# A change to a kernel

A Trainium2 kernel in raw Bass. Each change is traced through the code before it is run; then its result is given, and at the end why.

## The inputs

From the reference program:

~~~python
kernel_name = 'mk_gnn_preln_d1_gnn_r64_b75b6d'
_drawn_inputs = setup_inputs
def setup_inputs(seed: int=0):
    np.random.seed(seed)
    _w = jnp.asarray
    def _rec_inputs():
        import jax
        import jax.numpy as jnp
        _gk = jax.random.key(seed)
        x = -0.000202 + 1 * jax.random.normal(jax.random.fold_in(_gk, 1), (100000, 128), jnp.float32)
        src = jax.random.randint(jax.random.fold_in(_gk, 2), (50000,), 0, 100000, jnp.int32)
        dst = jax.random.randint(jax.random.fold_in(_gk, 3), (50000,), 0, 100000, jnp.int32)
        _o = jnp.argsort(dst, stable=True)
        src = src[_o]
        dst = dst[_o]
        edge_type_4 = jax.random.randint(jax.random.fold_in(_gk, 12), (50000,), 0, 4, jnp.int32)
        return (x, src, dst, edge_type_4)
    x, src, dst, edge_type_4 = _rec_inputs()
    def _L0_gnn_setup():
        import jax, jax.numpy as jnp
        import numpy as np
        N_NODES = 50000
        N_EDGES = 10000
        HIDDEN = 128
        EDGE_TYPES = 4
        key = jax.random.key(seed)
        ks = jax.random.split(key, 12)
        H, T = (HIDDEN, EDGE_TYPES)
        s1 = 1.0 / np.sqrt(2 * H)
        s2 = 1.0 / np.sqrt(H)
        return {'x': jax.random.normal(ks[0], (N_NODES, H), dtype=jnp.float32), 'edge_index': jax.random.randint(ks[1], (2, N_EDGES), 0, N_NODES, dtype=jnp.int64), 'edge_type': jax.random.randint(ks[2], (N_EDGES,), 0, T, dtype=jnp.int64), 'W1': jax.random.uniform(ks[3], (T, 2 * H, H), jnp.float32, -s1, s1), 'b1': jax.random.uniform(ks[4], (T, H), jnp.float32, -s1, s1), 'W2': jax.random.uniform(ks[5], (T, H, H), jnp.float32, -s2, s2), 'b2': jax.random.uniform(ks[6], (T, H), jnp.float32, -s2, s2), 'W_ih': jax.random.uniform(ks[7], (3 * H, H), jnp.float32, -s2, s2), 'W_hh': jax.random.uniform(ks[8], (3 * H, H), jnp.float32, -s2, s2), 'b_ih': jax.random.uniform(ks[9], (3 * H,), jnp.float32, -s2, s2), 'b_hh': jax.random.uniform(ks[10], (3 * H,), jnp.float32, -s2, s2)}
    _L0_gnn_all = _L0_gnn_setup()
    _L0_gnn_in = {k: v for k, v in _L0_gnn_all.items() if k in ('W1', 'b1', 'W2', 'b2', 'W_ih', 'W_hh', 'b_ih', 'b_hh')}
    del _L0_gnn_all
    return {'x': x, 'src': src, 'dst': dst, 'edge_type_4': edge_type_4, 'L0_gnn_W1': _L0_gnn_in['W1'], 'L0_gnn_b1': _L0_gnn_in['b1'], 'L0_gnn_W2': _L0_gnn_in['W2'], 'L0_gnn_b2': _L0_gnn_in['b2'], 'L0_gnn_W_ih': _L0_gnn_in['W_ih'], 'L0_gnn_W_hh': _L0_gnn_in['W_hh'], 'L0_gnn_b_ih': _L0_gnn_in['b_ih'], 'L0_gnn_b_hh': _L0_gnn_in['b_hh']}
def setup_inputs(seed=0):
    import zlib
    import numpy as np
    out = dict(_drawn_inputs(seed))
    spreads = {}
    factors = {'L0_gnn_b1': 27.024, 'L0_gnn_b2': 6.062, 'L0_gnn_b_hh': 4.909, 'L0_gnn_b_ih': 2.683}
    for name, (base, spread) in spreads.items():
        noise = np.random.default_rng([zlib.crc32(name.encode()), seed]).standard_normal(out[name].shape)
        drawn = base * np.exp(spread * noise) if base else spread * noise
        out[name] = jnp.asarray(drawn.astype(out[name].dtype))
    for name, factor in factors.items():
        out[name] = (out[name] * factor).astype(out[name].dtype)
    return out
~~~

## The kernel

This version passes the check below. Parts that the changes do not touch are left out, as marked.

~~~python
from contextlib import ExitStack
import concourse.bass as bass
from concourse import mybir
F32 = mybir.dt.float32
F32R = mybir.dt.float32r
I32 = mybir.dt.int32
ALU = mybir.AluOpType
ACT = mybir.ActivationFunctionType
AX_X = mybir.AxisListType.X
P = 128
D = 128
TYPES = 4
TILES = 4
GROUP = TILES * P
HALF = GROUP // 2
WIN = 64
EPS = 1e-5
RSQRT_SEED = 0x5F3759DF
CAP_TILES = 102
CAP = CAP_TILES * P
# ... lines 21 to 24 left out
UNROLL = 8
# ... lines 26 to 29 left out
PIECES = (32, 16, 8)
FIRST_PIECES = (26, 13)
LONGEST = PIECES[0]
# ... lines 33 to 35 left out
PICK_OPS = 22
# ... lines 37 to 43 left out
def pieces_of(k):
    return FIRST_PIECES if k == 0 else PIECES
# ... lines 46 to 63 left out
def gnn_layer(nc, x, edge_rows, dst_cols, dst_flat, types, W1, b1, W2, b2, WihT, WhhT, b_ih, b_hh, out):
    NODES = x.shape[0]
    NG = groups_of(NODES)
    EG = edge_rows.shape[1]
    ECOLS = EG * TILES
    EROWS = ECOLS * P
    SEGMENTS = -(-ECOLS // P)
    BOUNDS = 2 * NG
    BP = BOUNDS // 4
# ... lines 73 to 77 left out
    DENSE = TYPES * CAP
# ... lines 79 to 84 left out
    with ctx:
        def sb(name, shape, dt=F32):
            return ctx.enter_context(nc.sbuf_tensor(name, shape, dt))
        def sem(name):
            return ctx.enter_context(nc.semaphore(name))
        iota_i = sb("iota_i", [P, HALF], I32)
        iota = sb("iota", [P, HALF])
        part_i = sb("part_i", [P, 1], I32)
        part = sb("part", [P, 1])
        ident = sb("ident", [P, P])
# ... lines 95 to 113 left out
        row_is = sb("row_is", [P, 2])
        records = sb("records", [P, ECOLS, 2], I32)
        dst_i = sb("dst_i", [P, ECOLS], I32)
# ... lines 117 to 123 stand in the diff
        rank_i = sb("rank_i", [P, 4], I32)
        ranked = sb("ranked", [P, 4, TYPES + 1])
        count = sb("count", [P, 4, TYPES])
        starts_f = sb("starts_f", [P, 4, TYPES])
        starts_i = sb("starts_i", [P, 16], I32)
        starts_two = sb("starts_two", [BP, 2, 16], I32)
        starts = sb("starts_row", [1, 4 * BOUNDS], I32)
        limit_i = sb("limit_i", [P, 16], I32)
# ... lines 132 to 135 left out
        general = sb("general", [1, 1], I32)
# ... lines 137 to 175 left out
        type_rows = borrow(n_t[:], 0, GROUP).bitcast(I32).rearrange("p (k c) -> p k c", k=TILES)
        type_rows_f = borrow(n_t[:], GROUP, GROUP).rearrange("p (k c) -> p k c", k=TILES)
        edge_cols = borrow(n_n[:], 0, 2 * ECOLS).bitcast(I32).rearrange("p (g k) -> p g k", k=2 * TILES)
# ... lines 179 to 185 left out
        found_f = n_n[:].rearrange("p r w -> p (r w)").rearrange("p (b k c) -> p b k c", b=4, k=2)
        smaller = borrow(n_zc[:], 0, 4 * P).rearrange("p (b c) -> p b c", b=4)
        mine = borrow(n_zc[:], 4 * P, 4 * P).rearrange("p (b c) -> p b c", b=4)
# ... lines 189 to 193 left out
        ends = n_d[:].rearrange("p r w -> p (r w)").bitcast(I32).rearrange("p (k e c) -> p k e c", k=SEGMENTS, e=2)
        keys = borrow(n_out[:], 0, 2 * SEGMENTS * P).bitcast(I32).rearrange("p (k s c) -> p k s c", k=SEGMENTS, s=2)
        masks = n_sel[:].rearrange("p r k w -> p (r k w)").rearrange("p (k t c) -> p k t c", k=SEGMENTS, t=TYPES)
        pick_in = borrow(n_h[:], 0, 2 * P).rearrange("p (s c) -> p s c", s=2)
        tops, heights = (borrow(n_h[:], at * P, 2 * LONGEST).rearrange("p (s n) -> p s n", s=2) for at in (2, 3))
        forward, levels = (borrow(n_h[:], at * P, 2 * LONGEST).bitcast(I32).rearrange("p (s n) -> p s n", s=2)
                           for at in (4, 5))
        key_rise = borrow(n_h[:], 6 * P, P)
        key_level = borrow(n_h[:], 7 * P, P).bitcast(I32)
        early = e_msg[:].rearrange("p r t w -> p (r t w)")[:, UNROLL // 2 * 520:].bitcast(F32)
        picks_0 = early[:, 0:4 * P].bitcast(I32).rearrange("p (t s w) -> p t s w", t=TYPES, s=2)
        real, kind_rows = early[:, 6 * P:7 * P], early[:, 7 * P:8 * P]
# ... lines 206 to 211 stand in the diff
        list_base_i = spare_i[:, SEGMENTS * ROW_COLS:SEGMENTS * ROW_COLS + TYPES]
        list_base = spare[:, SEGMENTS * ROW_COLS:SEGMENTS * ROW_COLS + TYPES]
        first_row = rows_work[:, 0:TYPES]
        over = rows_work[:, TYPES:TYPES + len(PIECES) * TYPES].rearrange("p (z t) -> p z t", z=len(PIECES))
# ... lines 216 to 226 stand in the diff
        g_r = borrow(n_e[:], 0, 4 * D).rearrange("p (k d) -> p k d", k=4)
        g_msg = borrow(n_e[:], 4 * D, D)
        g_spread = borrow(n_e[:], 5 * D, D)
# ... lines 230 to 235 left out
        g_idx = sb("g_idx", [P, 3], I32)
# ... lines 237 to 245 left out
        bank = [ctx.enter_context(nc.psum_tensor(f"bank{b}", [P, GROUP], F32)) for b in range(8)]
        BT, BA, BRZ, BHN, BIN, BE0, BE1 = (0, 1), 2, 3, 4, 5, 6, 7
        hidden_part = slice(0, 2 * P)
        message_part = slice(2 * P, 4 * P)
# ... lines 250 to 255 stand in the diff
        s_split = sem("s_split")
        s_prep = sem("s_prep")
        s_passed = sem("s_passed")
# ... lines 259 to 261 left out
        s_src = sem("s_src")
        s_src_turned = sem("s_src_turned")
        s_counted = sem("s_counted")
        s_based = sem("s_based")
        s_rowed = sem("s_rowed")
        s_pick = sem("s_pick")
# ... lines 268 to 310 left out
        l_listed = [[sem(f"l_listed{k}_{pair_}") for pair_ in range(2)] for k in range(SEGMENTS)]
# ... lines 312 to 355 left out
        NODE_TILES = NG * TILES
# ... lines 357 to 359 left out
        CHECK_STEP = 14
        block = ctx.enter_context(nc.Block())
        TAIL = NODES - (NG - 1) * GROUP
        parts = [(k, min(P, TAIL - k * P)) for k in range(TILES) if TAIL > k * P]
        def unit_rows(table, q, pair_):
            two = table[2 * pair_ * CAP:2 * (pair_ + 1) * CAP, :].rearrange("(t c) w -> c t w", t=2)
# ... lines 366 to 379 stand in the diff
                load_segment(k)
            sp.dma_start(dst_i[:], dst_cols).then_inc(s_dst, 16)
            sp.dma_start(ends_types[:, 0, :], dst_flat[0:EROWS].rearrange("(c p) -> c p", p=P)).then_inc(s_table, 16)
            sp.dma_start(ends_types[:, 1, :], types[0, :].rearrange("(c p) -> c p", p=P)).then_inc(s_table, 16)
            sp.wait_ge(s_spread, 1)
            sp.dma_start(lists[0:TYPES * CAP, :].rearrange("(p c) k -> p (c k)", p=P), spread_rows).then_inc(s_padded, 16)
# ... lines 386 to 392 left out
            sp.dma_start(b2_two[:], b2.rearrange("(a t) o -> a (t o)", a=1).to_broadcast([P, TYPES * D])
                         ).then_inc(s_weights, 16)
            def load_rows(q, m):
# ... lines 396 to 402 stand in the diff
            for n in range(2):
                sp.dma_start(pairs[:, n, :], dst_flat[n:n + EROWS].rearrange("(p c) -> p c", p=P)
                             ).then_inc(s_pairs, 16)
            def starts_and_general(i):
# ... lines 407 to 413 left out
                    sp.dma_start(starts[:], starts_dram[0:4 * BOUNDS].rearrange("(a n) -> a n", a=1)
                                 ).then_inc(s_starts, 16)
                if i == GENERAL_STEP:
# ... lines 417 to 424 stand in the diff
                            sp.dma_start(node_sums[bass.ds(n * P, P), :], g_zero).then_inc(g_cleared, 16)
                        sp.dma_start(node_sums[NG * GROUP:NG * GROUP + P, :], g_zero).then_inc(g_cleared, 16)
                        sp.wait_ge(g_scattered, 16 * ECOLS)
# ... lines 428 to 436 left out
            def step(i, m):
# ... lines 438 to 445 left out
                if isinstance(i, int) and i == LIST_HEAD - 1:
                    for k in range(segment_of(q) + 1, SEGMENTS):
                        for pair_ in range(2):
                            wait_listed(k, pair_)
# ... lines 450 to 479 left out
        def _(pool):
# ... lines 481 to 503 left out
            def wait_half(h):
                job, side = h // 2, h % 2
                pool.wait_ge(s_pick, PICK_OPS * (job + 1))
                pool.wait_ge(s_rowed, 1 if job < TYPES else SEGMENTS)
# ... lines 508 to 551 left out
            def relative_tags(g, m):
# ... lines 553 to 560 left out
                G.tensor_tensor(n_rel[:, s % 2, :].rearrange("p (h k) -> p h k", h=2),
                                n_win[:, s, :, TAG].bitcast(F32).rearrange("p (h k) -> p h k", h=2),
                                base[:, bass.ds(2 * g, 2)].unsqueeze(2).to_broadcast([P, 2, 2]), ALU.add).then_inc(n_reled, 1)
            def half_of(i):
# ... lines 565 to 571 stand in the diff
                    pool.wait_ge(l_loaded[m % UNROLL], uses(i, m % UNROLL, UNROLL, 16))
                    if due(i - 7):
                        pool.wait_ge(e_normed, i - 7)
# ... lines 575 to 598 left out
        def _(dve):
            V = nc.vector
            chain = [0]
            def link(ins):
                chain[0] += 1
# ... lines 604 to 609 stand in the diff
                V.memset(turn_mask[:], 0)
                V.memset(odd[:], 0.0)
                V.memset(bn[:], 0.0)
                V.memset(ones128[:], 1.0)
                dve.wait_ge(s_iota, 1)
                link(V.tensor_copy(part[:], part_i[:]))
                link(V.tensor_copy(iota[:], iota_i[:]))
                V.tensor_scalar(above_r[:], iota[:, 0:P], part[:], None, ALU.is_gt)
                V.tensor_copy(ones_r[:], ones128[:])
                V.tensor_scalar(value_mask[:], part_i[:], 0.0, float((1 << VALUE_BITS) - 1), ALU.mult, ALU.add)
                V.tensor_scalar(level_mask[:], part_i[:], 0.0, float(SPAN << VALUE_BITS), ALU.mult, ALU.add)
                V.tensor_copy(spare_rows, spare_rows_i)
                V.tensor_copy(list_base, list_base_i)
                link(V.tensor_scalar(ident[:], iota[:, 0:P], part[:], None, ALU.is_equal))
# ... lines 624 to 642 stand in the diff
                link(V.tensor_copy(last_f[rows, k:k + 1], ends[rows, k, 1, P - 1:P]))
                V.tensor_scalar(far_end[rows, k:k + 1], first_f[rows, k:k + 1], float(SPAN), None, ALU.add)
                link(V.tensor_scalar(key_top[rows, k:k + 1], first_f[rows, k:k + 1],
                                     float(SPAN + (KEY_ONE >> VALUE_BITS)), float(1 << VALUE_BITS), ALU.add, ALU.mult))
                link(V.tensor_scalar(key_rise[rows, :], ends[rows, k, 1, :], -float(1 << VALUE_BITS), key_top[rows, k:k + 1],
# ... lines 648 to 654 stand in the diff
                                     turn_mask[rows, 1:2].to_broadcast([seg_rows[k], P]), ALU.bitwise_xor))
            def row_segment(k):
                rows = slice(0, seg_rows[k])
                n = seg_rows[k]
                dve.wait_ge(s_based, k + 1)
                link(V.scalar_tensor_tensor(out=found_here[rows, :], in0=bank[2][rows, k * TYPES:(k + 1) * TYPES],
                                            scalar=float(max(P * (k * P // TILES - MARGIN), 0)),
                                            in1=counted[rows, k, 0:TYPES], op0=ALU.is_ge, op1=ALU.mult))
                V.tensor_tensor(first_row[rows, :], bank[2][rows, k * TYPES:(k + 1) * TYPES], list_base[rows, :], ALU.add)
                for z, size in enumerate(pieces_of(k)):
                    ins = V.tensor_scalar(over[rows, z, :], found_here[rows, :], float(size), None, ALU.is_ge)
                link(ins)
                for z, size in enumerate(pieces_of(k)):
                    V.scalar_tensor_tensor(out=chosen[rows, z, :], in0=found_here[rows, :], scalar=float(2 * size),
                                           in1=over[rows, z, :], op0=ALU.is_le if z == 0 else ALU.is_lt, op1=ALU.mult)
                    V.scalar_tensor_tensor(out=target[rows, z, 1, :], in0=found_here[rows, :], scalar=-float(size),
                                           in1=first_row[rows, :], op0=ALU.add, op1=ALU.add)
# ... lines 672 to 682 stand in the diff
                out = (picks_0[rows, t] if k == 0 else picks[rows, job - TYPES]).rearrange("p s (n e) -> p s n e", e=2)
                def after(n):
                    dve.wait_ge(s_pick, PICK_OPS * job + n)
                V.tensor_tensor(pick_in[rows], keys[rows, k].bitcast(F32),
                                masks[rows, k, t, :].bitcast(F32).unsqueeze(1).to_broadcast([seg_rows[k], 2, P]), ALU.mult
                                ).then_inc(s_pick, 1)
                after(1)
                for n in range(LONGEST // 8):
                    cols = slice(8 * n, 8 * n + 8)
                    for side in range(2):
                        if n:
                            after(4 * n - 2 + side)
                            V.match_replace(out=pick_in[rows, side, :], in_to_replace=tops[rows, side, 8 * n - 8:8 * n],
                                            in_values=pick_in[rows, side, :], imm_value=0.0).then_inc(s_pick, 1)
                    for side in range(2):
                        if n:
                            after(4 * n + side)
                        V.max(out=tops[rows, side, cols], in_=pick_in[rows, side, :]).then_inc(s_pick, 1)
                after(15)
                V.tensor_tensor(forward[rows], tops[rows].bitcast(I32),
                                turn_mask[rows].unsqueeze(2).to_broadcast([seg_rows[k], 2, LONGEST]), ALU.bitwise_xor
                                ).then_inc(s_pick, 1)
                after(16)
                V.tensor_tensor(levels[rows], forward[rows],
                                level_mask[rows].unsqueeze(2).to_broadcast([seg_rows[k], 2, LONGEST]), ALU.bitwise_and
                                ).then_inc(s_pick, 1)
                for side in range(2):
                    turned = forward[rows, side, ::-1] if side else forward[rows, side, :]
                    V.tensor_tensor(out[:, side, :, 0], turned, value_mask[rows].to_broadcast([seg_rows[k], LONGEST]),
                                    ALU.bitwise_and).then_inc(s_pick, 1)
                after(17)
                V.tensor_scalar(heights[rows], levels[rows], -1.0 / (1 << VALUE_BITS), far_end[rows, k:k + 1], ALU.mult, ALU.add
                                ).then_inc(s_pick, 1)
                after(20)
# ... lines 717 to 733 stand in the diff
                V.tensor_copy(type_cols, bank[0][:, 0:ECOLS]).then_inc(g_type_rows, 1)
                dve.wait_ge(g_type_rows, 2)
                for t in range(TYPES):
                    V.tensor_scalar(place, type_cols, float(t), None, ALU.is_equal).then_inc(g_type_rows, 1)
                    dve.wait_ge(g_type_rows, 3 + 2 * t)
                    V.scalar_tensor_tensor(out=is_type[:, t, :], in0=dst_f[:], scalar=float(NODES), in1=place,
                                           op0=ALU.is_lt, op1=ALU.mult).then_inc(g_type_rows, 1)
                    dve.wait_ge(g_type_rows, 4 + 2 * t)
            def prepare_weights():
                dve.wait_ge(s_weights, 16 * N_WEIGHTS)
                dve.wait_ge(s_split, N_SPLITS)
                V.tensor_tensor(whh_lo[:], whh[:], whh_hi[:].bitcast(F32), ALU.subtract)
                V.tensor_tensor(wih_lo[:], wih[:], wih_hi[:].bitcast(F32), ALU.subtract)
# ... lines 747 to 750 left out
                V.scalar_tensor_tensor(out=b2_rows[:], in0=b2_lo[:].bitcast(F32), scalar=row_is[:, 1:2],
                                       in1=b2_parts[:], op0=ALU.mult, op1=ALU.add).then_inc(s_edges_ready, 1)
                link(V.tensor_tensor(bsum[:], bih[:], bhh[:], ALU.add))
                V.tensor_scalar(bneg[:], bsum[:], -1.0, None, ALU.mult).then_inc(s_gates_ready, 1)
                V.tensor_scalar(base[:], base_i[:], -1.0, None, ALU.mult).then_inc(s_bases, 1)
            def rank_bounds():
                V.tensor_copy(bound[:], bound_i[:])
                link(V.tensor_copy(bound_line, bound_line_i))
                for k in range(SEGMENTS):
                    rows = slice(0, seg_rows[k])
                    ins = V.tensor_scalar(passed[rows, k, :], bound_line[rows, :], last_f[rows, k:k + 1], None, ALU.is_gt)
                ins.then_inc(s_passed, 1)
            def take_ranks():
                dve.wait_ge(s_ranked, 1)
                link(V.tensor_copy(ranked[:], bank[3][:, 0:4 * (TYPES + 1)].rearrange("p (b t) -> p b t", b=4)))
                V.tensor_scalar(rank_i[:], ranked[:, :, TYPES], float(ECOLS - 1), None, ALU.min).then_inc(s_rank_i, 1)
            def list_totals():
                link(V.tensor_copy(listed[:], bank[3][:, 64:64 + SEGMENTS * TYPES].rearrange("p (k t) -> p k t", k=SEGMENTS)))
                for k in range(1, SEGMENTS):
# ... lines 770 to 783 stand in the diff
                link(V.tensor_tensor(descends, pairs[:, 0, :], pairs[:, 1, :], ALU.is_gt))
                V.tensor_reduce(odd[:, 0:1], descends, AX_X, ALU.add)
                list_totals()
                sizes = sized[:].rearrange("p (k t) -> p k t", k=SEGMENTS)
                for k in range(SEGMENTS - 1):
                    link(V.tensor_scalar(short[:, k, :], listed[:, SEGMENTS - 1, :],
                                         float(P * ((k + 1) * P // TILES - MARGIN)), None, ALU.min))
                link(V.tensor_tensor(short[:], listed[:, 0:SEGMENTS - 1, :], short[:], ALU.is_lt))
                V.tensor_reduce(odd[:, 1:2], short[:].rearrange("p k t -> p (k t)"), AX_X, ALU.add)
                V.tensor_scalar(sizes[:, 0, :], counted[:, 0, 0:TYPES], float(2 * FIRST_PIECES[0]), None, ALU.is_gt)
                link(V.tensor_scalar(sizes[:, 1:, :], counted[:, 1:, 0:TYPES], float(2 * LONGEST), None, ALU.is_gt))
                link(V.tensor_reduce(odd[:, 5:6], sized[:], AX_X, ALU.add))
                V.scalar_tensor_tensor(out=sizes[:, 0, :], in0=counted[:, 0, 0:TYPES], scalar=float(FIRST_PIECES[-1]),
# ... lines 797 to 814 left out
                for t in range(TYPES):
                    ins = V.scalar_tensor_tensor(out=late[0:BP, :, t], in0=limits[0:BP, :, t], scalar=float(t * CAP),
# ... lines 817 to 819 left out
                V.tensor_reduce(odd_sum[:], odd[:], AX_X, ALU.add).then_inc(s_odd, 1)
                dve.wait_ge(s_odd_summed, 1)
                V.tensor_scalar(general[:], bank[BT[0]][0:1, 0:1], 0.5, None, ALU.is_gt).then_inc(s_general, 1)
            def general_sums():
                dve.wait_ge(s_general, 1)
                with dve.If(dve.value_load(general[:], min_val=0, max_val=1) > 0):
                    type_edges()
                    V.memset(g_zero, 0.0).then_inc(g_blank, 1)
                    with dve.Fori(0, ECOLS) as c:
# ... lines 829 to 832 left out
                        V.tensor_copy(g_idx[:, 2:3], dst_i[:, bass.ds(c, 1)]).then_inc(g_indexed, 1)
# ... lines 834 to 838 left out
                        V.tensor_scalar(g_spread, ones128[:], g_dst[:], None, ALU.mult).then_inc(g_spreaded, 1)
# ... lines 840 to 844 left out
                        V.scalar_tensor_tensor(out=g_shift[:], in0=g_mv[:, :, 0], scalar=-1.0, in1=g_rstd[:],
                                               op0=ALU.mult, op1=ALU.mult).then_inc(g_ops, 1)
# ... lines 847 to 855 left out
                        for t in range(TYPES):
                            ins = V.tensor_scalar(g_r[:, t, :], bank[1][:, t * D:(t + 1) * D], b1_cols[:, t:t + 1], 0.0,
                                                  ALU.add, ALU.max)
                        ins.then_inc(g_relued, 1)
                        dve.wait_ge(g_messaged, 4 * c + 1)
                        V.tensor_scalar(g_msg, bank[2][:, 0:D], g_types[:, 0:1], None, ALU.mult).then_inc(g_messaged, 1)
                        for t in range(1, TYPES):
                            dve.wait_ge(g_messaged, 4 * c + 1 + t)
                            ins = V.scalar_tensor_tensor(out=g_msg, in0=bank[2][:, t * D:(t + 1) * D],
                                                         scalar=g_types[:, t:t + 1], in1=g_msg,
                                                         op0=ALU.mult, op1=ALU.add)
                            if t < TYPES - 1:
                                ins.then_inc(g_messaged, 1)
                            else:
                                ins.then_inc(g_ops, 1)
                        dve.wait_ge(g_across, c + 1)
                        V.tensor_scalar(g_same, bank[3][:, 0:D], g_dst[:], None, ALU.is_equal).then_inc(g_samed, 1)
# ... lines 873 to 875 left out
                    V.tensor_copy(g_tag[:], part[:]).then_inc(g_blank, 1)
                    dve.wait_ge(g_blank, 2)
                    with dve.Fori(0, NODE_TILES) as n:
# ... lines 879 to 882 left out
                        V.tensor_scalar(g_tag[:], g_tag[:], float(P), None, ALU.add).then_inc(g_blank, 1)
                        dve.wait_ge(g_blank, 2 * n + 4)
                        V.tensor_tensor(g_row_out[:, D:2 * D].bitcast(F32R), g_row_in, g_row_out[:, 0:D],
                                        ALU.subtract).then_inc(g_split, 1)
                    dve.wait_ge(s_starts, 16)
                    windows = starts[:].rearrange("p (b t) -> p b t", t=TYPES)
                    for t in range(TYPES):
                        ins = V.tensor_scalar(windows[:, :, t], base_i[0:1, :], DENSE + t * WIN, None, ALU.add)
                    ins.then_inc(g_starts, 1)
# ... lines 892 to 900 left out
            def node_stats(g, m, batch_m):
                s, r, slot = m % UNROLL, batch_m % 4, batch_m % UNROLL // 4
                tail = isinstance(g, int) and g == NG - 1
                dve.wait_ge(n_loaded[s], uses(g, s, UNROLL, 16) + (16 * (len(parts) - 1) if tail else 0))
# ... lines 905 to 908 left out
            def newton(first, n, slot):
                dve.wait_ge(ln_ops, first * (LN_ROOTS // 4) + n + 1)
                old, new = ((root, root2), (root2, root), (root, rstd[:, slot, :]))[n // 4]
                if n % 4 == 0:
                    ins = V.tensor_tensor(root_t[:], old[:], old[:], ALU.mult)
                elif n % 4 == 1:
                    ins = V.tensor_tensor(root_u[:], root_t[:], half_var[:], ALU.mult)
                elif n % 4 == 2:
                    ins = V.tensor_scalar(root_t[:], root_u[:], -1.0, 1.5, ALU.mult, ALU.add)
                elif n < 11:
                    ins = V.tensor_tensor(new[:], root_t[:], old[:], ALU.mult)
                else:
# ... lines 921 to 924 left out
                    V.tensor_tensor(new, root_t[:], old[:], ALU.mult).then_inc(ln_rooted, 4)
                    return
                ins.then_inc(ln_ops, 1)
            def ln_part(i, m, place):
# ... lines 929 to 939 left out
                elif (third, place) == (0, 7):
                    dve.wait_ge(ln_vared, first + 4)
                    V.tensor_scalar(root[:].bitcast(I32), half_var[:].bitcast(I32), -0.5, float(RSQRT_SEED - (1 << 22)),
                                    ALU.mult, ALU.add).then_inc(ln_ops, 1)
# ... lines 944 to 949 left out
                elif (third, place) == (2, 3):
                    dve.wait_ge(ln_rooted, first + 4)
                    V.scalar_tensor_tensor(out=shift[:, slot, :], in0=bn[:, slot, :, 1], scalar=-1.0, in1=rstd[:, slot, :],
                                           op0=ALU.mult, op1=ALU.mult).then_inc(ln_shifted, 4)
            def low_half(i, m):
                q, s = i - 10, (m - 10) % UNROLL
                if within(q, UNITS):
                    dve.wait_ge(e_high, q + 1)
                    V.tensor_tensor(e_msg[:, s, :, D:2 * D],
                                    bank[BE1][:, message_part].rearrange("p (t d) -> p t d", t=2),
                                    e_msg[:, s, :, 0:D].bitcast(F32), ALU.subtract).then_inc(e_low, 1)
            def step(i, m):
                g, s = i - LAG - 2, (m - LAG - 2) % 4
                if within(g, NG):
# ... lines 964 to 966 left out
                    V.tensor_tensor(n_out[:, s, :], n_xh[:, s, :], bank[BHN][:], ALU.subtract).then_inc(n_outed, 1)
# ... lines 968 to 972 left out
                if within(g, NG):
# ... lines 974 to 976 left out
                    for k in range(4):
                        ins = V.tensor_scalar(n_sel[:, s % 2, k, :], iota[:], n_rel[:, s % 2, k:k + 1], None, ALU.is_equal)
                    ins.then_inc(n_seled, 1)
# ... lines 980 to 984 left out
                if within(g, NG):
# ... lines 986 to 989 left out
                    V.scalar_tensor_tensor(out=bank[BIN][:], in0=bank[BHN][:], scalar=bhh[:, 2:3], in1=n_r[:, s, :],
                                           op0=ALU.add, op1=ALU.mult).then_inc(n_ted, 1)
# ... lines 992 to 997 left out
                if within(g, NG):
                    dve.wait_ge(n_hhi, g + 1)
                    V.tensor_tensor(n_h_lo[:, s % 2, :], bank[BT[s % 2]][:], n_h_hi[:, s % 2, :].bitcast(F32),
                                    ALU.subtract).then_inc(n_hlo, 1)
                ln_part(i, m, 4)
                if within(g, NG):
                    dve.wait_ge(n_ahi, g + 1)
                    V.tensor_tensor(n_a_lo[:, s % 2, :], bank[BA][:], n_a_hi[:, s % 2, :].bitcast(F32),
                                    ALU.subtract).then_inc(n_alo, 1)
# ... lines 1007 to 1019 left out
                if within(g, NG):
                    dve.wait_ge(n_ned, g + 1)
                    V.tensor_tensor(n_d[:, s, :], bank[BT[s]][:], n_n[:, s, :], ALU.subtract).then_inc(n_ded, 1)
                ln_part(i, m, 6)
                if within(g, NG):
                    dve.wait_ge(n_zed, g + 1)
                    dve.wait_ge(n_ded, g + 1)
                    if due(g - 1):
                        dve.wait_ge(n_back, g - 1)
# ... lines 1029 to 1035 stand in the diff
                        row_segment(k)
                for job in jobs_of(i):
                    pick_job(job)
                if isinstance(i, int) and i == 1:
# ... lines 1040 to 1044 left out
                if isinstance(i, int) and i == CHECK_STEP:
                    check_inputs()
                if isinstance(i, int) and i == GENERAL_STEP:
                    general_sums()
# ... lines 1049 to 1055 stand in the diff
            count_segment(0)
            key_segment(0)
            row_segment(0)
            for job in range(TYPES):
# ... lines 1060 to 1062 left out
        @block.scalar
        def _(act):
            A = nc.scalar
# ... lines 1066 to 1071 stand in the diff
                return (m - 7) % UNROLL // 4, 8 * third
            def normalise_edges(i, m, tiles):
                q, s = i - 7, (m - 7) % UNROLL
# ... lines 1075 to 1079 left out
                for k in tiles:
                    last = A.activation(e_h[:, s % 2, k, :], e_x[:, s, k, :], ACT.Relu,
# ... lines 1082 to 1084 left out
            def normalise_nodes(i, m, tiles):
                g, s = i - LAG + 2, (m - LAG + 2) % UNROLL
                if not within(g, NG):
# ... lines 1088 to 1094 stand in the diff
                for k in tiles:
                    cols = slice(k * D, (k + 1) * D)
                    last = A.activation(n_h[:, s % 2, cols], n_x[:, s, cols], ACT.Relu,
# ... lines 1098 to 1101 left out
            def load_x(i, m):
# ... lines 1103 to 1107 left out
                if isinstance(g, int) and g == NG - 1:
                    for k, rows in parts:
                        act.dma_start(n_x[0:rows, s, k * D:(k + 1) * D],
                                      x[g * GROUP + k * P:g * GROUP + k * P + rows, :]).then_inc(n_loaded[s], 16)
# ... lines 1112 to 1121 left out
            def store_out(i, m):
# ... lines 1123 to 1130 left out
                else:
                    act.dma_start(out[bass.ds(g * GROUP, GROUP), :].rearrange("(k p) d -> p k d", p=P),
                                  n_out[:, s, :].rearrange("p (k d) -> p k d", k=TILES)).then_inc(n_stored[s], 16)
            def step(i, m):
                normalise_edges(i, m, (0, 1))
                g, s = i - LAG, (m - LAG) % 2
                if within(g, NG):
# ... lines 1138 to 1140 left out
                    A.activation(n_r[:, s, :], bank[BRZ][:], ACT.Sigmoid, bias=bsum[:, 0:1]).then_inc(n_red, 1)
# ... lines 1142 to 1144 left out
                if within(q, UNITS):
# ... lines 1146 to 1148 left out
                    A.activation(e_ht[:, s, :], bank[BE0][:], ACT.Copy).then_inc(e_evaced, 1)
                g, s = i - LAG + 1, (m - LAG + 1) % 2
                if within(g, NG):
# ... lines 1152 to 1154 left out
                    A.activation(n_h_hi[:, s, :], bank[BT[s]][:], ACT.Copy).then_inc(n_hhi, 1)
                normalise_nodes(i, m, (0,))
                if within(g, NG):
                    act.wait_ge(n_summed, g + 1)
                    A.activation(n_a_hi[:, s, :], bank[BA][:], ACT.Copy).then_inc(n_ahi, 1)
# ... lines 1160 to 1173 left out
                if within(g, NG):
# ... lines 1175 to 1177 left out
                    A.activation(n_n[:, s, :], bank[BIN][:], ACT.Tanh, bias=bih[:, 2:3]).then_inc(n_ned, 1)
                load_x(i, m)
                if within(g, NG):
# ... lines 1181 to 1183 left out
                    A.activation(n_zc[:, s, :], bank[BRZ][:], ACT.Sigmoid, bias=bneg[:, 1:2],
# ... lines 1185 to 1187 left out
                if within(q, UNITS):
                    act.wait_ge(e_messaged, q + 1)
                    act.wait_ge(e_tagged, q + 1)
                    A.activation(e_msg[:, s, :, 0:D], bank[BE1][:, message_part].rearrange("p (t d) -> p t d", t=2),
                                 ACT.Copy).then_inc(e_high, 1)
            pipeline(nc, act, LAST, LOOP_END, step)
        @block.tensor
        def _(pe):
# ... lines 1196 to 1204 stand in the diff
                for earlier in range(k):
# ... lines 1206 to 1211 stand in the diff
            for b in range(4):
                o = bank[3][:, b * (TYPES + 1):(b + 1) * (TYPES + 1)]
                for k in range(SEGMENTS):
                    rows = slice(0, seg_rows[k])
                    T.matmul(o, passed[rows, k, b::4], counted[rows, k, :], start=k == 0, stop=k == SEGMENTS - 1)
            T.matmul(bank[3][:, 64:64 + SEGMENTS * TYPES], ones_r[:], counted_r[:, :, 0:TYPES], start=True, stop=True
# ... lines 1218 to 1220 left out
            T.matmul(bank[BIN][:], ones_r[:], b2_rows[:], start=True, stop=True)
# ... lines 1222 to 1234 left out
            def general_sums():
                pe.wait_ge(s_general, 1)
                with pe.If(pe.value_load(general[:], min_val=0, max_val=1) > 0):
# ... lines 1238 to 1241 left out
                    with pe.Fori(0, ECOLS) as c:
# ... lines 1243 to 1247 left out
                        T.transpose(bank[3][:, 0:P], g_spread, ident[:]).then_inc(g_across, 1)
# ... lines 1249 to 1262 left out
                        T.matmul(bank[4][:, 0:D], g_same, g_msg, start=True, stop=True).then_inc(g_added, 1)
# ... lines 1264 to 1347 left out
def kernel(**inputs):
# ... lines 1349 to 1351 left out
    src, dst, types = (np.asarray(inputs[n]) for n in ("src", "dst", "edge_type_4"))
# ... lines 1353 to 1381 left out
~~~

## The check

Each version is built for the chip and then run in the instruction-level simulator with its race detector on. The run must end, and the outputs must be finite and agree with the reference within bounds. A version can fail by a data race, a semaphore race, a deadlock, NaN or inf, wrong values, a read of memory that it has not written, or a refusal by the build. The simulator fills memory that was never written with NaN and refuses most reads of bytes that still belong to an earlier tile.

## Change 1, to the kernel above

~~~diff
--- before.py
+++ after.py
@@ -117,7 +117,7 @@
         dst_f = sb("dst_f", [P, ECOLS])
         is_type = sb("is_type", [P, TYPES, ECOLS], F32R)
         list_rows = sb("list_rows", [P, SEGMENTS, len(PIECES), 2, TYPES], I32)
-        picks = sb("picks", [P, (SEGMENTS - 1) * TYPES, 2, 2 * LONGEST], I32)
+        picks = sb("picks", [P, (SEGMENTS - 2) * TYPES + 1, 2, 2 * LONGEST], I32)
         rows_now = sb("rows_now", [P, UNROLL, 2, 2], I32)
         bound_i = sb("bound_i", [P, 4], I32)
         bound = sb("bound", [P, 4])
@@ -206,6 +206,7 @@
         spare_i, spare = early[:, 8 * P:9 * P].bitcast(I32), early[:, 9 * P:10 * P]
         rows_work = early[:, 10 * P:11 * P]
         src_f = early[:, 11 * P:11 * P + ECOLS]
+        src_tail = early[:, 11 * P + ECOLS:12 * P + ECOLS]
         ROW_COLS = 2 * len(PIECES) * TYPES
         spare_rows_i = spare_i[:, 0:SEGMENTS * ROW_COLS].rearrange("p (k z s t) -> p k z s t", k=SEGMENTS, z=len(PIECES), s=2)
         spare_rows = spare[:, 0:SEGMENTS * ROW_COLS].rearrange("p (k z s t) -> p k z s t", k=SEGMENTS, z=len(PIECES), s=2)
@@ -216,11 +217,16 @@
         chosen = rows_work[:, 16:16 + len(PIECES) * TYPES].rearrange("p (z t) -> p z t", z=len(PIECES))
         found_here = rows_work[:, 96:96 + TYPES]
         target = rows_work[:, 32:32 + ROW_COLS].rearrange("p (z s t) -> p z s t", z=len(PIECES), s=2)
+        own_target = rows_work[:, 64:64 + 2 * len(PIECES)].rearrange("p (z s) -> p z s", z=len(PIECES))
         value_mask = sb("value_mask", [P, 1], I32)
         level_mask = sb("level_mask", [P, 1], I32)
         turn_mask = sb("turn_mask", [P, 2], I32)
         counted = sb("counted", [P, SEGMENTS, TYPES + 1])
         counted_r = sb("counted_r", [P, SEGMENTS, TYPES + 1], F32R)
+        own_from = sb("own_from", [P, TYPES + 1])
+        own_is = sb("own_is", [P, TYPES])
+        own_kind = sb("own_kind", [P, 1])
+        own_count = sb("own_count", [P, 1])
         g_x = borrow(n_d[:], 0, 2 * D).rearrange("p (k d) -> p k d", k=2)
         g_h = borrow(n_d[:], 2 * D, 2 * D).rearrange("p (k d) -> p k d", k=2)
         g_ht = borrow(n_d[:], 4 * D, 2 * D)
@@ -250,6 +256,8 @@
         s_edges = sem("s_edges")
         s_dst = sem("s_dst")
         s_rows = [sem(f"s_rows{k}") for k in range(SEGMENTS)]
+        s_blank = sem("s_blank")
+        s_kept = sem("s_kept")
         s_weights = sem("s_weights")
         s_pairs = sem("s_pairs")
         s_iota = sem("s_iota")
@@ -366,14 +374,23 @@
             return two[bass.ds((q - pair_) * (P // 2), P), :, :]
         def segment_of(q):
             return min(SEGMENTS - 1, -(-(q // 2 + 1 + MARGIN) // (P // TILES)) - 1)
-        seg_rows = [min(P, ECOLS - k * P) for k in range(SEGMENTS)]
+        true_rows = [min(P, ECOLS - k * P) for k in range(SEGMENTS)]
+        FOLDED = SEGMENTS - 1
+        SHARE = P // TYPES
+        tail = true_rows[FOLDED]
+        assert tail <= SHARE
+        seg_rows = true_rows[:FOLDED] + [P]
+        JOBS = FOLDED * TYPES + 1
         @block.sync
         def _(sp):
             def load_segment(k):
-                rows = slice(0, seg_rows[k])
-                flat = slice(k * P * P, k * P * P + seg_rows[k] * P)
-                sp.dma_start(type_rows[rows, k, :], types[0, flat].rearrange("(c p) -> c p", p=P)).then_inc(s_rows[k], 16)
-                sp.dma_start(ends[rows, k, 1, :], dst_flat[flat].rearrange("(c p) -> c p", p=P)).then_inc(s_rows[k], 16)
+                flat = slice(k * P * P, k * P * P + true_rows[k] * P)
+                if k == FOLDED:
+                    sp.wait_ge(s_blank, 1)
+                for t in range(TYPES if k == FOLDED else 1):
+                    rows = slice(t * SHARE, t * SHARE + true_rows[k])
+                    sp.dma_start(type_rows[rows, k, :], types[0, flat].rearrange("(c p) -> c p", p=P)).then_inc(s_rows[k], 16)
+                    sp.dma_start(ends[rows, k, 1, :], dst_flat[flat].rearrange("(c p) -> c p", p=P)).then_inc(s_rows[k], 16)
             load_segment(0)
             sp.dma_start(edge_cols, edge_rows).then_inc(s_edges, 16)
             for k in range(1, SEGMENTS):
@@ -396,7 +413,10 @@
                 s = m % UNROLL
                 sp.dma_start(rows_now[:, s], unit_rows(lists, q, m % 2)).then_inc(l_loaded[s], 16)
             def wait_listed(k, pair_):
-                sp.wait_ge(l_listed[k][pair_], 2 * len(pieces_of(k)) * 16)
+                if k == FOLDED:
+                    sp.wait_ge(l_listed[k][0], len(pieces_of(k)) * 16)
+                else:
+                    sp.wait_ge(l_listed[k][pair_], 2 * len(pieces_of(k)) * 16)
             for q in range(2):
                 wait_listed(0, q)
                 load_rows(q, q)
@@ -417,8 +437,8 @@
                     sp.wait_ge(s_general, 1)
                     with sp.If(sp.value_load(general[:], min_val=0, max_val=1) > 0):
                         for k in range(SEGMENTS):
-                            sp.dma_start(type_rows[0:seg_rows[k], k, :],
-                                         types[0, k * P * P:k * P * P + seg_rows[k] * P].rearrange("(c p) -> c p", p=P)
+                            sp.dma_start(type_rows[0:true_rows[k], k, :],
+                                         types[0, k * P * P:k * P * P + true_rows[k] * P].rearrange("(c p) -> c p", p=P)
                                          ).then_inc(g_typed, 16)
                         sp.wait_ge(g_blank, 1)
                         with sp.Fori(0, NODE_TILES) as n:
@@ -565,7 +585,7 @@
                 if not isinstance(i, int) or i < WRITE_FROM or (i - WRITE_FROM) % WRITE_EVERY:
                     return None
                 h = 2 * TYPES + (i - WRITE_FROM) // WRITE_EVERY
-                return h if h < 2 * TYPES * SEGMENTS else None
+                return h if h < 2 * JOBS else None
             def step(i, m):
                 h = half_of(i)
                 if within(i, UNITS):
@@ -604,6 +624,9 @@
                 ins.then_inc(s_prep, 1)
                 dve.wait_ge(s_prep, chain[0])
             def begin():
+                V.memset(type_rows[:, FOLDED, :], 0)
+                V.memset(ends[:, FOLDED, 1, :], NG * GROUP).then_inc(s_blank, 1)
+                V.memset(src_tail, 0.0)
                 V.memset(counted[:], 0.0)
                 V.memset(first_f[:], 0.0)
                 V.memset(last_f[:], 0.0)
@@ -624,19 +647,32 @@
                 V.tensor_tensor(turn_mask[:, 1:2], value_mask[:], level_mask[:], ALU.bitwise_or)
             def count_segment(k):
                 rows = slice(0, seg_rows[k])
-                dve.wait_ge(s_rows[k], 32)
+                dve.wait_ge(s_rows[k], 32 * (TYPES if k == FOLDED else 1))
                 link(V.tensor_scalar(real[rows, :], ends[rows, k, 1, :], float(NODES), None, ALU.is_lt))
                 link(V.scalar_tensor_tensor(out=kind_rows[rows, :], in0=type_rows[rows, k, :], scalar=1.0,
                                             in1=real[rows, :], op0=ALU.add, op1=ALU.mult))
-                for t in range(TYPES):
-                    ins = V.tensor_scalar(masks[rows, k, t, :], kind_rows[rows, :], float(t + 1), None, ALU.is_equal)
-                link(ins)
-                V.memset(counted[rows, k, TYPES:], 1.0)
-                link(V.tensor_reduce(counted[rows, k, 0:TYPES], masks[rows, k, :, :].bitcast(F32), AX_X, ALU.add))
+                V.memset(counted[0:true_rows[k], k, TYPES:], 1.0)
+                if k == FOLDED:
+                    link(V.tensor_scalar(own_from[:], iota[:, 0:TYPES + 1], float(SHARE), part[:], ALU.mult, ALU.is_le))
+                    V.tensor_tensor(own_is[:], own_from[:, 0:TYPES], own_from[:, 1:TYPES + 1], ALU.subtract)
+                    link(V.tensor_reduce(own_kind[:], own_from[:, 0:TYPES], AX_X, ALU.add))
+                    link(V.tensor_scalar(masks[rows, k, 0, :], kind_rows[rows, :], own_kind[:], None, ALU.is_equal))
+                    link(V.tensor_reduce(own_count[:], masks[rows, k, 0, :].bitcast(F32), AX_X, ALU.add))
+                    link(V.tensor_scalar(counted[:, k, 0:TYPES], own_is[:], own_count[:], None, ALU.mult))
+                else:
+                    for t in range(TYPES):
+                        ins = V.tensor_scalar(masks[rows, k, t, :], kind_rows[rows, :], float(t + 1), None, ALU.is_equal)
+                    link(ins)
+                    link(V.tensor_reduce(counted[rows, k, 0:TYPES], masks[rows, k, :, :].bitcast(F32), AX_X, ALU.add))
                 V.tensor_copy(counted_r[:, k, :], counted[:, k, :]).then_inc(s_counted, 1)
             def turn_sources():
                 dve.wait_ge(s_edges, 16)
                 V.tensor_copy(src_f.rearrange("p (g j) -> p g j", j=TILES), edge_cols[:, :, 0:TILES]).then_inc(s_src, 1)
+            def turn_tail():
+                dve.wait_ge(s_src, 1)
+                V.tensor_copy(src_tail.rearrange("p (t r) -> p t r", t=TYPES)[:, :, 0:tail],
+                              src_f[:, FOLDED * P:FOLDED * P + tail].unsqueeze(1).to_broadcast([P, TYPES, tail])
+                              ).then_inc(s_src, 1)
             def key_segment(k):
                 rows = slice(0, seg_rows[k])
                 V.tensor_copy(first_f[rows, k:k + 1], ends[rows, k, 1, 0:1])
@@ -648,7 +684,7 @@
                                      ALU.mult, ALU.add))
                 V.tensor_scalar(key_level[rows, :], key_rise[rows, :], float(KEY_ONE),
                                 float(KEY_ONE + (SPAN << VALUE_BITS)), ALU.max, ALU.min)
-                dve.wait_ge(s_src_turned, SEGMENTS)
+                dve.wait_ge(s_src_turned, SEGMENTS if k == FOLDED else FOLDED)
                 link(V.tensor_copy(ends[rows, k, 0, :], bank[1][rows, k * P:(k + 1) * P]))
                 link(V.tensor_tensor(keys[rows, k, 0, :], key_level[rows, :], ends[rows, k, 0, :], ALU.bitwise_or))
                 link(V.tensor_tensor(keys[rows, k, 1, :], keys[rows, k, 0, :],
@@ -672,11 +708,18 @@
                 nz = len(pieces_of(k))
                 link(V.tensor_copy(target[rows, 0:nz, 0, :],
                                    first_row[rows, :].unsqueeze(1).to_broadcast([n, nz, TYPES])))
-                link(V.tensor_tensor(target[rows, 0:nz], target[rows, 0:nz], spare_rows[rows, k, 0:nz], ALU.subtract))
+                spare_k = spare_rows[rows, k, 0:nz]
+                if k == FOLDED:
+                    spare_k = spare_rows[rows, k, 0:nz, :, 0:1].to_broadcast([n, nz, 2, TYPES])
+                link(V.tensor_tensor(target[rows, 0:nz], target[rows, 0:nz], spare_k, ALU.subtract))
                 link(V.tensor_tensor(target[rows, 0:nz], target[rows, 0:nz],
                                      chosen[rows, 0:nz].unsqueeze(2).to_broadcast([n, nz, 2, TYPES]), ALU.mult))
-                V.tensor_tensor(list_rows[rows, k, 0:nz], target[rows, 0:nz], spare_rows[rows, k, 0:nz], ALU.add
-                                ).then_inc(s_rowed, 1)
+                if k == FOLDED:
+                    link(V.tensor_reduce(own_target, target[rows, 0:nz], AX_X, ALU.add))
+                    V.tensor_tensor(list_rows[rows, k, 0:nz, :, 0], own_target, spare_rows[rows, k, 0:nz, :, 0], ALU.add
+                                    ).then_inc(s_rowed, 1)
+                else:
+                    V.tensor_tensor(list_rows[rows, k, 0:nz], target[rows, 0:nz], spare_k, ALU.add).then_inc(s_rowed, 1)
             def pick_job(job):
                 k, t = job // TYPES, job % TYPES
                 rows = slice(0, seg_rows[k])
@@ -717,17 +760,11 @@
                 for side in range(2):
                     turned = heights[rows, side, ::-1] if side else heights[rows, side, :]
                     V.tensor_scalar(out[:, side, :, 1], turned, float(NODES - 1), 0.0, ALU.min, ALU.max).then_inc(s_pick, 1)
-            def keep_records():
-                dve.wait_ge(s_dst, 16)
-                V.tensor_copy(dst_f[:], dst_i[:])
-                for k in range(2):
-                    V.tensor_copy(records[:, :, k:k + 1].rearrange("p (g j) a -> p g (j a)", j=TILES),
-                                  edge_cols[:, :, k * TILES:(k + 1) * TILES])
             def type_edges():
                 link(V.memset(type_rows_f, 0.0))
                 dve.wait_ge(g_typed, 16 * SEGMENTS)
                 for k in range(SEGMENTS):
-                    rows = slice(0, seg_rows[k])
+                    rows = slice(0, true_rows[k])
                     ins = V.tensor_copy(type_rows_f[rows, k, :], type_rows[rows, k, :])
                 ins.then_inc(g_type_rows, 1)
                 dve.wait_ge(g_type_turned, 1)
@@ -770,14 +807,19 @@
                     link(V.tensor_tensor(listed[:, k, :], listed[:, k, :], listed[:, k - 1, :], ALU.add))
             def find_starts():
                 dve.wait_ge(s_found, 16 * 4)
+                dve.wait_ge(s_kept, 3)
                 link(V.tensor_copy(found_f, found))
                 link(V.tensor_tensor(smaller, found_f[:, :, 0], bound[:].unsqueeze(2).to_broadcast([P, 4, P]), ALU.is_lt))
                 for t in range(TYPES):
-                    link(V.scalar_tensor_tensor(out=mine, in0=found_f[:, :, 1], scalar=float(t), in1=smaller,
-                                                op0=ALU.is_equal, op1=ALU.mult))
-                    link(V.tensor_reduce(count[:, :, t:t + 1].rearrange("p b a -> p (b a)"), mine, AX_X, ALU.add))
-                    link(V.scalar_tensor_tensor(out=starts_f[:, :, t], in0=ranked[:, :, t], scalar=float(t * CAP),
-                                                in1=count[:, :, t], op0=ALU.add, op1=ALU.add))
+                    for b in range(4):
+                        ins = V.scalar_tensor_tensor(out=mine[:, b, :], in0=found_f[:, b, 1], scalar=float(t),
+                                                     in1=smaller[:, b, :], op0=ALU.is_equal, op1=ALU.mult,
+                                                     accum_out=count[:, b, t:t + 1])
+                    link(ins)
+                    V.scalar_tensor_tensor(out=starts_f[:, :, t], in0=ranked[:, :, t], scalar=float(t * CAP),
+                                           in1=count[:, :, t], op0=ALU.add, op1=ALU.add).then_inc(s_prep, 1)
+                    chain[0] += 1
+                dve.wait_ge(s_prep, chain[0])
                 V.tensor_copy(starts_i[:], starts_f[:].rearrange("p b t -> p (b t)")).then_inc(s_starts_i, 1)
             def check_inputs():
                 dve.wait_ge(s_pairs, 32)
@@ -1029,7 +1071,7 @@
                     V.tensor_tensor(n_e[:, s, :], n_d[:, s, :], n_zc[:, s, :], ALU.mult).then_inc(n_eed, 1)
                 ln_part(i, m, 7)
                 if isinstance(i, int) and i == 0:
-                    keep_records()
+                    turn_tail()
                     for k in range(1, SEGMENTS):
                         count_segment(k)
                         key_segment(k)
@@ -1049,7 +1091,7 @@
             def jobs_of(i):
                 if not isinstance(i, int) or not 1 <= i < CHECK_STEP:
                     return range(0)
-                total, steps = TYPES * (SEGMENTS - 1), CHECK_STEP - 1
+                total, steps = JOBS - TYPES, CHECK_STEP - 1
                 return range(TYPES + total * (i - 1) // steps, TYPES + total * i // steps)
             begin()
             turn_sources()
@@ -1066,6 +1108,12 @@
             act.wait_ge(s_weights, 16 * N_WEIGHTS)
             for full, high in ((whh, whh_hi), (wih, wih_hi), (b2_two, b2_hi)):
                 A.activation(high[:], full[:], ACT.Copy).then_inc(s_split, 1)
+            act.wait_ge(s_dst, 16)
+            A.activation(dst_f[:], dst_i[:], ACT.Copy).then_inc(s_kept, 1)
+            act.wait_ge(s_edges, 16)
+            for k in range(2):
+                A.activation(records[:, :, k:k + 1].rearrange("p (g j) a -> p g (j a)", j=TILES),
+                             edge_cols[:, :, k * TILES:(k + 1) * TILES], ACT.Copy).then_inc(s_kept, 1)
             def wait_norm(i, m):
                 third = (m - 7) % 4
                 act.wait_ge(ln_shifted, i - 7 - third + 4)
@@ -1088,7 +1136,7 @@
                     return
                 slot, col = wait_norm(i, m)
                 if 0 in tiles and isinstance(g, int) and g == 0:
-                    act.wait_ge(s_pick, PICK_OPS * SEGMENTS * TYPES)
+                    act.wait_ge(s_pick, PICK_OPS * JOBS)
                 if 0 in tiles and due(g - 1):
                     act.wait_ge(n_turned, g - 1)
                     act.wait_ge(n_xhed, g - 1)
@@ -1196,9 +1244,8 @@
             T = nc.tensor
             pe.wait_ge(s_src, 1)
             pe.wait_ge(s_counted, 1)
-            for k in range(SEGMENTS):
-                T.transpose(bank[1][0:seg_rows[k], k * P:(k + 1) * P], src_f[:, k * P:k * P + seg_rows[k]], ident[:]
-                            ).then_inc(s_src_turned, 1)
+            for k in range(FOLDED):
+                T.transpose(bank[1][:, k * P:(k + 1) * P], src_f[:, k * P:(k + 1) * P], ident[:]).then_inc(s_src_turned, 1)
             def place_segment(k):
                 pe.wait_ge(s_counted, k + 1)
                 o = bank[2][0:seg_rows[k], k * TYPES:(k + 1) * TYPES]
@@ -1206,6 +1253,8 @@
                     T.matmul(o, ones_r[:, 0:seg_rows[k]], counted_r[:, earlier, 0:TYPES], start=earlier == 0, stop=False)
                 T.matmul(o, above_r[:, 0:seg_rows[k]], counted_r[:, k, 0:TYPES], start=k == 0, stop=True).then_inc(s_based, 1)
             place_segment(0)
+            pe.wait_ge(s_src, 2)
+            T.transpose(bank[1][:, FOLDED * P:(FOLDED + 1) * P], src_tail, ident[:]).then_inc(s_src_turned, 1)
             for k in range(1, SEGMENTS):
                 place_segment(k)
             pe.wait_ge(s_passed, 1)
~~~

### Trace

1. Hunks in order.
   - `picks` shrinks to `(SEGMENTS - 2) * TYPES + 1` entries.
   - `src_tail` is added in `early`, and `own_target` in `rows_work`. Four small `own_*` tensors and the semaphores `s_blank` and `s_kept` are added.
   - `true_rows`, `FOLDED`, `SHARE`, `tail`, `seg_rows` and `JOBS` are defined.
   - `load_segment` loads the last segment four times, at partitions 0, 32, 64 and 96.
   - `wait_listed`, the general reload and `half_of` get new counts.
   - `begin` blanks the folded `type_rows` and `ends`, plus `src_tail`.
   - `count_segment`, `key_segment` and `row_segment` get folded branches, and `turn_tail` is new.
   - `keep_records` moves from DVE to ACT.
   - `find_starts` uses `accum_out`.
   - PE makes three early transposes into `bank[1]` and one later.

2. Sizes. 50000 edges in groups of 512 give 98 groups, so `ECOLS` = 392, `SEGMENTS` = 4, `FOLDED` = 3, `tail` = 8 and `SHARE` = 32. The assertion 8 <= 32 holds. `JOBS` = 3*4+1 = 13. Job 12 decodes to k = 3, t = 0 and uses `picks[rows, 8]`, the last of 9 entries. `half_of` ends at h = 25. `jobs_of` spreads 13-4 = 9 jobs over steps 1 to 13. The ACT wait becomes 22*13 = 286, which is exactly what the jobs produce.

3. Does `src_tail` fit? It spans 1408+392 = 1800 to 1928. `early` starts at 4*520; eight slots of 520 would leave 2080 columns, though the `e_msg` declaration itself is left out. `own_target` takes columns 64 to 70, between `target` (32 to 56) and `found_here` (96 to 100). No overlap.

4. Loading. Can the blanking overwrite loaded rows? `memset(ends...)` carries `s_blank`, and SP executes `sp.wait_ge(s_blank, 1)` before the folded loads. The `type_rows` memset precedes it in DVE's strict FIFO. Eight DMAs give 128, and `count_segment(3)` waits for `32 * 4` = 128, a full count. `begin` waits for nothing before the memset, so SP cannot deadlock there.

5. Folded arithmetic. `own_from` is 32*j <= p. At p = 40 it is 1,1,0,0,0, so `own_is` selects type 1 and `own_kind` = 2, matching `kind_rows` = type + 1. At p = 127 it is 1,1,1,1,0 and the kind is 4. Blank rows hold `NG * GROUP` = 100352 >= 100000, so `real` = 0 and the mask is zero. `above_r` sums lower partitions. For type t only block t contributes, so the prefix matches the unfolded one. The ones column is set only on partitions 0 to 7, so the row rank is not counted four times.

6. Row targets. For foreign types `found_here` = 0, so `over` and `chosen` are 0. The reduce over t leaves only the owner's value, and adding the spare at t = 0 gives either the target or the spare. Every dependent read follows a `link`. Whether spare numbers for 128 partitions of segment 3 stay in range lies in lines left out.

7. Listing count. Originally a pair of types required `2 * len * 16`. One job now requires `len * 16` = 48, half of that. Job 12 has t = 0, hence pair 0. The DMA lines are left out, but the ratio is consistent.

8. Moved copies. ACT waits for `s_dst` 16 and `s_edges` 16, then raises `s_kept` three times. `find_starts` waits for 3 before writing `found_f` over `n_n`, which holds `edge_cols`. Later DVE readers of `dst_f` therefore follow it. Integer values near 100000 are exact in fp32 on ScalarE.

9. `find_starts`. Four accumulated instructions write `count[:, b, t:t+1]`, and `link(ins)` waits before `starts_f` reads them. The unlinked `starts_f` increments are covered by `dve.wait_ge(s_prep, chain[0])`. The Trainium skill lists an accumulator output but does not state this instruction's reduction; a sum is the natural reading.

10. `bank[1]`. Previously all four transposes preceded every `key_segment` read, through `wait_ge(s_src_turned, SEGMENTS)`. Now PE writes columns 0 to 383 at `s_src` = 1, giving `s_src_turned` = 3. `key_segment(0)` waits for 3 and reads columns 0 to 127. `turn_tail`, later on DVE, raises `s_src` to 2, so the tail transpose follows that read. Segment 0 is ordered.

11. Is segment 1 ordered? After `turn_tail`, DVE runs `count_segment(1)` and `key_segment(1)`. Their waits are `s_rows[1]`, DVE's own `s_prep`, and `s_src_turned` >= `FOLDED` = 3, already met. DVE then reads `bank[1][rows, 128:256]`. Meanwhile PE, released by `s_src` = 2, writes `bank[1][:, 384:512]` and only then raises `s_src_turned` to 4. No printed wait in this stretch requires 4. The columns are disjoint, but both touch bank 1 on all four quadrants.

12. Could another wait close it? `row_segment(1)` waits for `s_based` >= 2, and PE raises that in `place_segment(1)` after the tail transpose. That orders `key_segment(2)`, and `key_segment(3)` waits for 4 directly. `row_segment(1)` comes after the segment 1 read, so that read stays open. The Trainium skill's PSUM page says a TensorE write and a VectorE read in one bank and quadrant collide even at disjoint columns, and asks for guarding by bank. In time, about a dozen DVE operations separate `turn_tail` from the read while PE needs one transpose, so an actual overlap is unlikely. The ordering itself is absent.

13. Weighing. Values, counts and liveness close as far as printed. The remaining doubts are the accumulator's reduction, the hidden spare range, and the unordered PE write and DVE read in bank 1. The last is visible in the code on every schedule and is met early, at step 0. A detector that works by ordering should report it as a PSUM bank conflict; one that looks only at bytes or at actual overlap would let it through. The forecast is a data race, with considerable doubt.

Verdict before the run: it fails with a data race (chance of passing: 44 in 100).

### Result

The version failed with a data race.

~~~text
PsumBankConflict: PSUM bank conflict (core 0): DVE READ(bank1) and the earlier PE WRITE(bank1) both use PSUM bank 1, partitions 0-31, and nothing orders them: the earlier instruction is PE instruction #5 and engine DVE is only synchronized with PE instructions through #4.
Prior Instruction I-19247 :  PE Matmult wait:S[s_src]>=2 out=[dt.float32@bank1_set+384:[[512, 128], [1, 128]]] in=[dt.float32@ident_set:[[128, 128], [1, 128]], dt.float32@e_msg_set+3880:[[4160, 128], [1, 128]]] start_tensor_calc=True stop_tensor_calc=True is_transpose=True tile_size=(128, 128) tile_position=(0, 0)  update:S[s_src_turned]++1
Current Instruction I-11759 : DVE TensorCopy wait:S[s_src_turned]>=3 out=[dt.int32@n_d_set+256:[[1024, 128], [1, 128]]] in=[dt.float32@bank1_set+128:[[512, 128], [1, 128]]]  update:S[s_prep]++1
~~~

## Trying a fix

Step 11 found this: PE instruction #5 is the tail transpose into `bank1_set+384`, and the DVE TensorCopy of `bank1_set+128`, waiting for `s_src_turned` >= 3, is `key_segment(1)`. Every segment after 0 must wait for `SEGMENTS`; segment 0 cannot, because `turn_tail` follows it.

~~~diff
--- before.py
+++ after.py
@@ -685,5 +685,5 @@
                 V.tensor_scalar(key_level[rows, :], key_rise[rows, :], float(KEY_ONE),
                                 float(KEY_ONE + (SPAN << VALUE_BITS)), ALU.max, ALU.min)
-                dve.wait_ge(s_src_turned, SEGMENTS if k == FOLDED else FOLDED)
+                dve.wait_ge(s_src_turned, SEGMENTS if k else FOLDED)
                 link(V.tensor_copy(ends[rows, k, 0, :], bank[1][rows, k * P:(k + 1) * P]))
                 link(V.tensor_tensor(keys[rows, k, 0, :], key_level[rows, :], ends[rows, k, 0, :], ALU.bitwise_or))
~~~

The wait for 4 puts the tail transpose before the segment 1 read; the segment 0 read already precedes `turn_tail`. A deadlock is not in sight: DVE raises `s_src` to 2 before that wait, and PE needs only `s_counted` 1 besides. Reads of `bank[2]` stay ordered through `s_based` and `s_counted`. Remaining doubts are the accumulator's reduction and the hidden spare range, so a pass is likely but not sure. Chance of passing: 86 in 100.

The patched version passed the check.

The run confirms that the raised wait removes the conflict and that no second fault shows for this input; it was not run on a chip. It cures the fault, and gives up the overlap of segment 1's read with the tail transpose. "Every segment after 0 must wait for `SEGMENTS`" is too strong: by step 12, segment 2 was already ordered through `s_based`, and segment 3 already waited for 4.

## Why change 1 failed

The deciding rule is that a PSUM bank is guarded per bank and quadrant, not per address; it comes from the Trainium skill's PSUM page. Before the change, all four transposes preceded the first read, because `key_segment` waited for `SEGMENTS`.

The result on a chip can suffer: that page measured an error status and mostly wrong read data in such a collision. This needs an overlap in time.

The trace in hindsight. Step 11 decided it, and step 12 rightly ruled out the waits that might have closed it. The message confirms step 3's sum: `e_msg_set+3880` is 2080 + 1800, and a row of 4160 leaves 2080 columns. It also settles step 13's doubt: the checker goes by ordering and by bank, although the columns are disjoint. Steps 6 and 7 rested partly on left-out lines (the spare numbers, the listing DMAs), and step 9 on a natural reading of `accum_out`. The patched version leaves those lines alone and passed, so they hold in the simulator for this input. The trace named no second fault, and none showed.

To carry over. When a write to a PSUM bank is moved later, or a wait that covered it is lowered, check every access by another engine to the same bank and quadrants, even on other columns, against that write.
